# A change to a kernel

A Trainium2 kernel in Tile for eight cores. Each change is traced through the code before it is run; then its result is given, and at the end why.

## The inputs

From the reference program:

~~~python
kernel_name = 'mk_prb_d1_jaxref_r8_142960'
~~~

The reference program's inputs, by name, type and shape, before any split over the cores:

~~~text
L0_attn_x: bfloat16 [8, 1024, 128]
L0_attn_qkv_w: bfloat16 [128, 384]
L0_attn_qkv_b: bfloat16 [384]
L0_attn_gate_w: bfloat16 [128, 128]
L0_attn_gate_b: bfloat16 [128]
L0_attn_ln_g: bfloat16 [128]
L0_attn_ln_b: bfloat16 [128]
L0_ffn_router_w: bfloat16 [8, 128]
L0_ffn_router_b: bfloat16 [8]
L0_ffn_temperature: bfloat16 [1]
L0_ffn_wg: bfloat16 [8, 128, 256]
L0_ffn_wp: bfloat16 [8, 128, 256]
L0_ffn_wo: bfloat16 [8, 256, 128]
~~~

## The kernel

This version passes the check below.

~~~python
import math
from concourse import mybir
from concourse.libnrt import PhysicalAddress, get_dma_mask_from_physical, logical_to_physical_core_id
F32 = mybir.dt.float32
BF16 = mybir.dt.bfloat16
AF = mybir.ActivationFunctionType
ALU = mybir.AluOpType
AX = mybir.AxisListType
LN_EPS = 1e-5
DEN_EPS = 1e-6
GATE_EPS = 1e-8
def _core(arm, rank):
    logical = arm.logical - arm.logical % 8 + rank
    return PhysicalAddress.from_phys(logical_to_physical_core_id(logical, arm.node_id_4), node_id=arm.node_id_4)
def input_shard_spec():
    return {"L0_attn_x": (("core_a", "core_b", "hbm"), None, None)}
def kernel(tc, ins, outs):
    nc = tc.nc
    x_d = ins["L0_attn_x"]
    out = outs[0]
    T, D, E, FF, J = 1024, 128, 8, 256, 8
    with tc.sbuf_pool(name="const", bufs=1) as cp, tc.sbuf_pool(name="work", bufs=2) as wp, \
            tc.sbuf_pool(name="small", bufs=1) as sp, \
            tc.psum_pool(name="psm", bufs=6) as psm, tc.psum_pool(name="pso", bufs=1) as pso:
        def med(name, shape, dt=F32):
            return psm.tile(shape, dt, tag="m", name=name)
        def rtr(name, shape, dt=F32):
            return pso.tile(shape, dt, tag="o1", name=name)
        x_nat = cp.tile([128, J, D], BF16, name="x_nat")
        xs_src = x_d[0].rearrange("(c p i) d -> p c (i d)", p=128, i=2)
        xv = x_nat[:].rearrange("p (c i) d -> p c (i d)", i=2)
        vec = cp.tile([32, 128], BF16, name="vec")
        rbt = cp.tile([128, 16], BF16, name="rbt")
        wqkv = cp.tile([128, 512], BF16, name="wqkv")
        vec2 = cp.tile([32, 128], BF16, name="vec2")
        row = cp.tile([1, 256], BF16, name="row")
        qb = ins["L0_attn_qkv_b"]
        vlg = cp.tile([1, 128], BF16, name="vlg")
        wg = cp.tile([128, E, FF], BF16, name="wg")
        wgs = ins["L0_ffn_wg"].rearrange("e d f -> d e f")
        nc.sync.dma_start(out=xv[:, 0:2, :], in_=xs_src[:, 0:2, :])
        nc.sync.dma_start(out=vec[0:8, :], in_=ins["L0_ffn_router_w"][:, :])
        nc.sync.dma_start(out=xv[:, 2:4, :], in_=xs_src[:, 2:4, :])
        nc.sync.dma_start(out=rbt[:, 8:9], in_=ins["L0_ffn_temperature"][:].unsqueeze(0).to_broadcast([128, 1]))
        nc.sync.dma_start(out=vlg[:, :], in_=ins["L0_attn_ln_g"][:].unsqueeze(0))
        nc.sync.dma_start(out=wqkv[:, 0:384], in_=ins["L0_attn_qkv_w"][:, :])
        nc.sync.dma_start(out=wqkv[:, 384:512], in_=ins["L0_attn_gate_w"][:, :])
        nc.sync.dma_start(out=rbt[:, 0:8], in_=ins["L0_ffn_router_b"][:].unsqueeze(0).to_broadcast([128, 8]))
        nc.sync.dma_start(out=vec2[0:1, :], in_=ins["L0_attn_ln_b"][:].unsqueeze(0))
        nc.sync.dma_start(out=vec2[1:2, :], in_=ins["L0_attn_gate_b"][:].unsqueeze(0))
        nc.sync.dma_start(out=vec2[2:5, :], in_=qb.rearrange("(a d) -> a d", a=3))
        nc.sync.dma_start(out=row[0:1, :], in_=qb[128:384].unsqueeze(0))
        wpj = cp.tile([128, E, FF], BF16, name="wpj")
        wo = cp.tile([128, E, 2, D], BF16, name="wo")
        wps = ins["L0_ffn_wp"].rearrange("e d f -> d e f")
        wos = ins["L0_ffn_wo"].rearrange("e (c p) d -> p e c d", p=128)
        for dst, src in ((wg, wgs), (wpj, wps), (wo, wos)):
            for h in range(2):
                s = slice(4 * h, 4 * h + 4)
                nc.sync.dma_start(out=dst[:, s], in_=src[:, s])
        def smt(name, shape, dt=F32):
            return sp.tile(shape, dt, name=name)
        identf = cp.tile([128, 128], F32, name="identf")
        ident = cp.tile([128, 128], BF16, name="ident")
        warm = cp.tile([128, 512], BF16, name="warm")
        mask = cp.tile([128, 2, 2, 128], BF16, name="mask")
        ones = cp.tile([128, 512], BF16, name="ones")
        onesf = cp.tile([128, 128], F32, name="onesf")
        onesd = cp.tile([128, 128], BF16, name="onesd")
        vaug = cp.tile([128, J, D + 1], BF16, name="vaug")
        cst = cp.tile([128, 4], F32, name="cst")
        dmy = cp.tile([128, 1], F32, name="dmy")
        V, A, G, PE = nc.vector, nc.scalar, nc.gpsimd, nc.tensor
        H = [slice(0, 512), slice(512, 1024)]
        brow = smt("brow", [128, 256], BF16)
        def bj(a):
            return a.unsqueeze(2).to_broadcast([128, J, E])
        def be(a):
            return a.unsqueeze(1).to_broadcast([128, J, E])
        ET = mybir.EngineType
        order = tc.manual_schedule(engines={ET.PE, ET.Activation, ET.DVE, ET.Pool})
        order.__enter__()
        V.memset(ident[:], 1.0)
        G.affine_select(out=ident[:], in_=ident[:], compare_op=ALU.is_equal, fill=0.0, base=0,
                        pattern=[[-1, 128]], channel_multiplier=1)
        V.memset(warm[:], 0.0)
        V.memset(cst[:, 0:1], LN_EPS)
        V.memset(cst[:, 1:2], LN_EPS * LN_EPS)
        V.memset(cst[:, 2:3], math.log(2.0))
        A.activation(out=dmy[:], in_=cst[:, 0:1], func=AF.Sqrt)
        warm_ps = pso.tile([128, 512], F32, tag="o1", name="warm_ps")
        for _ in range(4):
            PE.matmul(out=warm_ps[:], lhsT=warm[:, 0:128], rhs=warm[:], start=True, stop=True)
        V.memset(onesd[:], 1.0 / D)
        V.memset(onesf[:], 1.0)
        V.memset(vaug[:, :, D:D + 1], 1.0)
        V.memset(ones[:], 1.0)
        G.memset(brow[:], 0.0)
        V.tensor_copy(out=identf[:], in_=ident[:])
        G.memset(mask[:], 1.0)
        G.affine_select(out=mask[:], in_=mask[:], compare_op=ALU.is_ge, fill=0.0, base=0,
                        pattern=[[0, 2], [0, 2], [1, 128]], channel_multiplier=-1)
        G.affine_select(out=mask[:, 1, 0, :], in_=mask[:, 1, 0, :], compare_op=ALU.is_ge, fill=0.0, base=-1,
                        pattern=[[1, 128]], channel_multiplier=-1)
        st = smt("st", [128, J, 6])
        xrT = cp.tile([128, J, 128], BF16, name="xrT")
        pv = rtr("pv", [128, 8], BF16)
        PE.transpose(out=pv[:], in_=vec[0:8, :], identity=ident[0:8, 0:8])
        mu, var, dm = smt("mu", [128, J]), smt("var", [128, J]), smt("dm", [128, J])
        rwT, itemp, wc = smt("rwT", [128, 8], BF16), smt("itemp", [128, 1]), smt("wc", [128, 8])
        w3, bT = smt("w3", [128, 24], BF16), smt("bT", [128, 8])
        raw_ps = {}
        def raw_t(h):
            pt = med("pt", [128, 4, 128], BF16)
            for jj in range(4):
                PE.transpose(out=pt[:, jj, :], in_=x_nat[:, 4 * h + jj, :], identity=ident[:])
            raw_ps[h] = pt
        def raw_t_copy(h):
            A.copy(out=xrT[:, 4 * h:4 * h + 4, :], in_=raw_ps[h][:])
        def bn(j):
            V.bn_stats(out=st[:, j, :], in_=x_nat[:, j, :])
        def warmup(n):
            wt = med("warm_t", [128, 512])
            for _ in range(n):
                PE.matmul(out=wt[:], lhsT=warm[:, 0:128], rhs=warm[:], start=True, stop=True)
        sqs, rstd, s2, ms2 = smt("sqs", [128, 2, J]), smt("rstd", [128, J]), smt("s2", [128, J]), smt("ms2", [128, J])
        xn2 = cp.tile([128, J, D], BF16, name="xn2")
        xnT = cp.tile([128, T], BF16, name="xnT")
        lngc, cols, lnb = smt("lngc", [128, 1]), smt("cols", [128, 8]), smt("lnb", [128, 1], BF16)
        wqs, pws = smt("wqs", [128, 512], BF16), smt("pws", [128, 8])
        HJ = [slice(0, 4), slice(4, 8)]
        def var1(h):
            V.tensor_tensor(out=dm[:, HJ[h]], in0=st[:, HJ[h], 1], in1=st[:, HJ[h], 4], op=ALU.subtract)
            V.tensor_tensor(out=var[:, HJ[h]], in0=st[:, HJ[h], 2], in1=st[:, HJ[h], 5], op=ALU.add)
        def var2(h):
            V.scalar_tensor_tensor(out=dm[:, HJ[h]], in0=dm[:, HJ[h]], scalar=0.25, in1=dm[:, HJ[h]],
                                   op0=ALU.mult, op1=ALU.mult)
        def var3(h):
            V.scalar_tensor_tensor(out=var[:, HJ[h]], in0=var[:, HJ[h]], scalar=1.0 / D, in1=dm[:, HJ[h]],
                                   op0=ALU.mult, op1=ALU.add)
        def sqrt2(h):
            A.activation(out=sqs[:, 1, HJ[h]], in_=var[:, HJ[h]], func=AF.Sqrt, bias=cst[:, 1:2], scale=1.0 + LN_EPS)
        def s2_step(h):
            V.reciprocal(out=s2[:, HJ[h]], in_=sqs[:, 1, HJ[h]])
        def mu_step(h):
            G.tensor_tensor(out=mu[:, HJ[h]], in0=st[:, HJ[h], 1], in1=st[:, HJ[h], 4], op=ALU.add)
        def ms2_step(h):
            V.scalar_tensor_tensor(out=ms2[:, HJ[h]], in0=mu[:, HJ[h]], scalar=-0.5, in1=s2[:, HJ[h]],
                                   op0=ALU.mult, op1=ALU.mult)
        def xn2_step(eng, j):
            eng.tensor_scalar(out=xn2[:, j, :], in0=x_nat[:, j, :], scalar1=s2[:, j:j + 1],
                              scalar2=ms2[:, j:j + 1], op0=ALU.mult, op1=ALU.add)
        def mm_xnT(h):
            pt = med("pt", [128, 512], BF16)
            for jj in range(4):
                PE.transpose(out=pt[:, jj * 128:(jj + 1) * 128], in_=xn2[:, 4 * h + jj, :], identity=ident[:])
            return pt
        bcol = smt("bcol", [128, 4])
        qT = cp.tile([128, T], BF16, name="qT")
        kT = cp.tile([128, T], BF16, name="kT")
        th = cp.tile([128, T], F32, name="th")
        kk = cp.tile([128, T], F32, name="kk")
        ek = cp.tile([128, T], F32, name="ek")
        eqx = cp.tile([128, T], F32, name="eqx")
        qpos = cp.tile([128, 512], F32, name="qpos")
        pgs, pks, pqs, pvs = {}, {}, {}, {}
        def mm_gate(h):
            pgs[h] = med("pg", [128, 512])
            PE.matmul(out=pgs[h][:], lhsT=wqs[:, 384:512], rhs=xnT[:, H[h]], start=True, stop=True)
        def mm_k(h):
            pks[h] = med("pk", [128, 512])
            PE.matmul(out=pks[h][:], lhsT=wqs[:, 128:256], rhs=xnT[:, H[h]], start=True, stop=False)
            PE.matmul(out=pks[h][:], lhsT=brow[:, 0:128], rhs=ones[:], start=False, stop=True)
        def mm_q(h):
            pqs[h] = pso.tile([128, 512], F32, tag="o0", name="pq1") if h else med("pq", [128, 512])
            PE.matmul(out=pqs[h][:], lhsT=wqs[:, 0:128], rhs=xnT[:, H[h]], start=True, stop=True)
        def mm_v(h):
            pvs[h] = med("pvv", [128, 4, 128])
            for jj in range(4):
                j = 4 * h + jj
                o = pvs[h][:, jj, :]
                PE.matmul(out=o, lhsT=xnT[:, j * 128:(j + 1) * 128], rhs=wqs[:, 256:384],
                          start=(jj == 0), stop=False, skip_group_check=True)
                PE.matmul(out=o, lhsT=ones[:, 0:128], rhs=brow[:, 128:256], start=False, stop=(jj == 3),
                          skip_group_check=True)
        def a_tanh(h):
            A.activation(out=th[:, H[h]], in_=pgs[h][:], func=AF.Tanh, scale=0.5, bias=bcol[:, 2:3])
        def v_kk(h):
            V.scalar_tensor_tensor(out=kk[:, H[h]], in0=th[:, H[h]], scalar=1.0, in1=pks[h][:],
                                   op0=ALU.add, op1=ALU.mult)
        def g_mk(h):
            G.tensor_scalar(out=ek[:, H[h]], in0=kk[:, H[h]], scalar1=0.0, scalar2=None, op0=ALU.min)
            G.tensor_scalar(out=kk[:, H[h]], in0=kk[:, H[h]], scalar1=0.0, scalar2=None, op0=ALU.max)
        def a_rk(h):
            A.activation(out=ek[:, H[h]], in_=kk[:, H[h]], func=AF.Relu, scale=-0.5)
        def a_ek(h):
            A.activation(out=ek[:, H[h]], in_=ek[:, H[h]], func=AF.Exp, scale=0.5 if h == 0 else -1.0,
                         bias=cst[:, 2:3])
        def v_kT(h):
            V.scalar_tensor_tensor(out=kT[:, H[h]], in0=kk[:, H[h]], scalar=2.0, in1=ek[:, H[h]],
                                   op0=ALU.add, op1=ALU.max)
        def g_pk(h):
            G.tensor_scalar(out=kk[:, H[h]], in0=kk[:, H[h]], scalar1=0.0, scalar2=None, op0=ALU.max)
        def g_kT(h):
            G.tensor_tensor(out=kT[:, H[h]], in0=kk[:, H[h]], in1=ek[:, H[h]], op=ALU.add)
        def a_rq(h):
            A.activation(out=eqx[:, H[h]], in_=pqs[h][:], func=AF.Relu, scale=-1.0, bias=bcol[:, 0:1])
        def a_eq(h):
            A.activation(out=eqx[:, H[h]], in_=eqx[:, H[h]], func=AF.Exp, scale=-1.0)
        def a_pq(h):
            A.activation(out=qpos[:], in_=pqs[h][:], func=AF.Relu, bias=bcol[:, 3:4])
        def g_qT(h):
            G.tensor_tensor(out=qT[:, H[h]], in0=qpos[:], in1=eqx[:, H[h]], op=ALU.add)
        def v_qT(h):
            V.scalar_tensor_tensor(out=qT[:, H[h]], in0=pqs[h][:], scalar=bcol[:, 1:2], in1=eqx[:, H[h]],
                                   op0=ALU.add, op1=ALU.max)
        def a_v(h):
            A.copy(out=vaug[:, 4 * h:4 * h + 4, 0:D], in_=pvs[h][:])
        rg = cp.tile([128, 2, E, 2, 512], BF16, name="rg")
        pgm = {}
        def mm_g(b, k):
            pgm[b, k] = med("pgm", [128, 512])
            PE.matmul(out=pgm[b, k][:], lhsT=wg[:, k // 2, (k % 2) * 128:(k % 2 + 1) * 128],
                      rhs=xnT[:, H[b]], start=True, stop=True)
        def a_g(b, k):
            A.activation(out=rg[:, b, k // 2, k % 2, :], in_=pgm[b, k][:], func=AF.Relu)
        gq = [(b, k) for b in range(2) for k in range(2 * E)]
        gpos = [0, 0]
        def gm(n):
            for _ in range(n):
                if gpos[0] < len(gq):
                    mm_g(*gq[gpos[0]])
                    gpos[0] += 1
        def ga(n):
            for _ in range(n):
                if gpos[1] < gpos[0]:
                    a_g(*gq[gpos[1]])
                    gpos[1] += 1
        def pje(a):
            return a.rearrange("p j e -> p (j e)")
        def pej(a):
            return a.rearrange("p j e -> p e j")
        raw_t(0)
        A.copy(out=rwT[:], in_=pv[:])
        pw = rtr("pw", [128, 8])
        PE.matmul(out=pw[:], lhsT=onesd[:], rhs=rwT[:], start=True, stop=True)
        A.copy(out=pws[:], in_=pw[:])
        raw_t_copy(0)
        raw_t(1)
        warmup(3)
        for j in range(4):
            bn(j)
        var1(0)
        bn(4)
        var2(0)
        mu_step(0)
        bn(5)
        var3(0)
        sqrt2(0)
        raw_t_copy(1)
        G.tensor_tensor(out=wc[:], in0=rwT[:], in1=pws[:], op=ALU.subtract)
        G.tensor_copy(out=w3[:, 0:8], in_=wc[:])
        G.tensor_tensor(out=wc[:], in0=wc[:], in1=w3[:, 0:8], op=ALU.subtract)
        G.tensor_copy(out=w3[:, 8:16], in_=wc[:])
        G.tensor_tensor(out=w3[:, 16:24], in0=wc[:], in1=w3[:, 8:16], op=ALU.subtract)
        V.tensor_scalar(out=itemp[:], in0=rbt[:, 8:9], scalar1=0.1, scalar2=None, op0=ALU.max)
        bn(6)
        V.reciprocal(out=itemp[:], in_=itemp[:])
        bn(7)
        s2_step(0)
        var1(1)
        ms2_step(0)
        var2(1)
        mu_step(1)
        var3(1)
        xn2_step(V, 1)
        xn2_step(G, 2)
        A.activation(out=xn2[:, 0, :], in_=x_nat[:, 0, :], func=AF.Identity, scale=s2[:, 0:1], bias=ms2[:, 0:1])
        sqrt2(1)
        A.activation(out=sqs[:, 0, :], in_=var[:], func=AF.Sqrt, bias=cst[:, 0:1])
        xn2_step(V, 3)
        pr = pso.tile([128, J, 24], F32, tag="o0", name="pr")
        for j in range(J):
            PE.matmul(out=pr[:, j, :], lhsT=xrT[:, j, :], rhs=w3[:], start=(j == 0), stop=(j == J - 1),
                      skip_group_check=True)
        warmup(3)
        plg = med("plg", [128, 1], BF16)
        PE.transpose(out=plg[:], in_=vlg[0:1, :], identity=ident[0:1, 0:1])
        G.tensor_scalar(out=bT[:], in0=rbt[:, 0:8], scalar1=itemp[:], scalar2=None, op0=ALU.mult)
        A.activation(out=dmy[:], in_=sqs[:, 1, 0:1], func=AF.Exp, scale=0.0)
        px0 = mm_xnT(0)
        prs, sc, rm = smt("prs", [128, J, E]), smt("sc", [128, J, E]), smt("rm", [128, J])
        rsT = smt("rsT", [128, J])
        V.tensor_reduce(out=prs[:], in_=pr[:].rearrange("p j (s e) -> p j e s", s=3), axis=AX.X, op=ALU.add)
        s2_step(1)
        V.reciprocal(out=rstd[:], in_=sqs[:, 0, :])
        ms2_step(1)
        V.tensor_scalar(out=rsT[:], in0=rstd[:], scalar1=itemp[:], scalar2=None, op0=ALU.mult)
        for j in (6, 7):
            xn2_step(G, j)
        V.tensor_tensor(out=sc[:], in0=prs[:], in1=bj(rsT[:]), op=ALU.mult)
        pb = med("pb", [128, 8], BF16)
        PE.transpose(out=pb[:, 0:5], in_=vec2[0:5, :], identity=ident[0:5, 0:5])
        V.tensor_copy(out=lnb[:], in_=pb[:, 0:1])
        V.tensor_copy(out=cols[:, 0:5], in_=pb[:, 0:5])
        pbias = med("pbias", [128, 2])
        PE.matmul(out=pbias[:, 0:1], lhsT=wqkv[:, 0:128], rhs=lnb[:], start=True, stop=False, skip_group_check=True)
        PE.matmul(out=pbias[:, 1:2], lhsT=wqkv[:, 384:512], rhs=lnb[:], start=False, stop=True, skip_group_check=True)
        pbr = pso.tile([1, 256], F32, tag="o0", name="pbr")
        PE.matmul(out=pbr[:], lhsT=lnb[:], rhs=wqkv[:, 128:384], start=True, stop=False)
        PE.matmul(out=pbr[:], lhsT=ones[0:1, 0:1], rhs=row[0:1, :], start=False, stop=True)
        A.copy(out=brow[0:1, :], in_=pbr[:])
        V.tensor_tensor(out=sc[:], in0=sc[:], in1=be(bT[:]), op=ALU.add)
        V.tensor_copy(out=xnT[:, H[0]], in_=px0[:])
        V.tensor_reduce(out=rm[:], in_=sc[:], axis=AX.X, op=ALU.max)
        V.tensor_copy(out=lngc[:], in_=plg[:])
        xn2_step(V, 4)
        warmup(1)
        V.tensor_tensor(out=sc[:], in0=sc[:], in1=bj(rm[:]), op=ALU.subtract)
        xn2_step(V, 5)
        V.tensor_scalar(out=wqs[:], in0=wqkv[:], scalar1=lngc[:], scalar2=None, op0=ALU.mult)
        gm(2)
        pst = rtr("pst", [64, 128])
        PE.transpose(out=pst[:], in_=pje(sc[:]), identity=identf[:])
        px1 = mm_xnT(1)
        mm_gate(0)
        Ex = smt("Ex", [128, J, E])
        m64, cm = smt("m64", [64, 1]), smt("cm", [128, E])
        ga(1)
        A.activation(out=Ex[:], in_=sc[:], func=AF.Exp)
        A.copy(out=xnT[:, H[1]], in_=px1[:])
        V.tensor_reduce(out=m64[:], in_=pst[:], axis=AX.X, op=ALU.max)
        V.tensor_tensor(out=bcol[:, 2:3], in0=pbias[:, 1:2], in1=cols[:, 1:2], op=ALU.add)
        V.tensor_scalar(out=bcol[:, 2:3], in0=bcol[:, 2:3], scalar1=0.5, scalar2=None, op0=ALU.mult)
        V.scalar_tensor_tensor(out=bcol[:, 0:1], in0=pbias[:, 0:1], scalar=-1.0, in1=cols[:, 2:3],
                               op0=ALU.mult, op1=ALU.subtract)
        qf, mr, rs1 = smt("qf", [128, J]), smt("mr", [128, J]), smt("rs1", [128, J])
        base = cp.tile([128, J, D], F32, name="base")
        G.tensor_tensor(out=qf[:], in0=rstd[:], in1=rstd[:], op=ALU.mult)
        G.tensor_tensor(out=mr[:], in0=mu[:], in1=rstd[:], op=ALU.mult)
        G.tensor_scalar(out=rs1[:], in0=rstd[:], scalar1=1.0, scalar2=None, op0=ALU.add)
        G.tensor_tensor(out=qf[:], in0=qf[:], in1=var[:], op=ALU.mult)
        G.tensor_scalar(out=mr[:], in0=mr[:], scalar1=-0.5, scalar2=None, op0=ALU.mult)
        G.tensor_scalar(out=qf[:], in0=qf[:], scalar1=LN_EPS, scalar2=None, op0=ALU.add)
        def g_base0(js):
            for j in js:
                G.tensor_scalar(out=base[:, j, :], in0=x_nat[:, j, :], scalar1=rs1[:, j:j + 1],
                                scalar2=mr[:, j:j + 1], op0=ALU.mult, op1=ALU.add)
        r, rsum, c = smt("r", [128, J]), smt("rsum", [128, J]), smt("c", [128, E])
        K, Q, PP = (smt(n, [128, J, E]) for n in ("K", "Q", "PP"))
        rs, eq, srt = smt("rs", [128, J]), smt("eq", [128, J, E]), smt("srt", [128, J, 8])
        def colsum():
            pc = rtr("pc", [128, J, E])
            PE.matmul(out=pje(pc[:]), lhsT=onesf[:], rhs=pje(PP[:]), start=True, stop=True)
            return pc
        def colnorm(pc):
            V.tensor_reduce(out=c[:], in_=pej(pc[:]), axis=AX.X, op=ALU.add)
            V.reciprocal(out=c[:], in_=c[:])
            V.tensor_tensor(out=Q[:], in0=PP[:], in1=be(c[:]), op=ALU.mult)
        def rownorm():
            V.tensor_reduce(out=rsum[:], in_=Q[:], axis=AX.X, op=ALU.add)
            V.reciprocal(out=r[:], in_=rsum[:])
            V.tensor_tensor(out=PP[:], in0=Q[:], in1=bj(r[:]), op=ALU.mult)
        a_tanh(0)
        pmb = rtr("pmb", [128, J, E])
        PE.matmul(out=pje(pmb[:]), lhsT=m64[:].to_broadcast([64, 128]), rhs=identf[0:64, 0:64], start=True, stop=True)
        gm(1)
        mm_gate(1)
        mm_k(0)
        mm_q(0)
        V.tensor_reduce(out=rsum[:], in_=Ex[:], axis=AX.X, op=ALU.add)
        V.reciprocal(out=r[:], in_=rsum[:])
        V.tensor_scalar(out=bcol[:, 1:2], in0=bcol[:, 0:1], scalar1=-1.0, scalar2=1.0, op0=ALU.mult, op1=ALU.add)
        V.tensor_scalar(out=bcol[:, 3:4], in0=bcol[:, 0:1], scalar1=-1.0, scalar2=None, op0=ALU.mult)
        V.tensor_reduce(out=cm[:], in_=pej(pmb[:]), axis=AX.X, op=ALU.max)
        V.tensor_tensor(out=sc[:], in0=sc[:], in1=be(cm[:]), op=ALU.subtract)
        A.activation(out=K[:], in_=sc[:], func=AF.Exp)
        a_tanh(1)
        ga(1)
        a_rq(0)
        a_eq(0)
        ga(1)
        V.tensor_tensor(out=PP[:], in0=K[:], in1=bj(r[:]), op=ALU.mult)
        pc = colsum()
        v_kk(0)
        g_mk(0)
        gm(1)
        mm_k(1)
        gm(1)
        warmup(1)
        ga(1)
        colnorm(pc)
        rownorm()
        pc = colsum()
        v_kk(1)
        mm_q(1)
        gm(2)
        a_ek(0)
        g_kT(0)
        ga(1)
        a_rk(1)
        a_ek(1)
        ga(2)
        colnorm(pc)
        gm(2)
        rownorm()
        pc = colsum()
        g_pk(1)
        v_qT(0)
        k_nat = cp.tile([128, 6, D], BF16, name="k_nat")
        mm_v(0)
        ga(2)
        mm_v(1)
        gm(1)
        def mm_knat(js):
            ptk = med("ptk", [128, len(js), 128], BF16)
            for n_, j in enumerate(js):
                PE.transpose(out=ptk[:, n_, :], in_=kT[:, j * 128:(j + 1) * 128], identity=ident[:])
            A.copy(out=k_nat[:, js[0]:js[-1] + 1, :], in_=ptk[:])
        ATm = cp.tile([128, 4, 2, 2, 128], BF16, name="ATm")
        att = cp.tile([128, 4, 2, D], F32, name="att")
        pas = {}
        def mm_a(ch):
            pas[ch] = rtr("pa", [128, 2, 256])
            for i in range(2):
                j = 2 * ch + i
                PE.matmul(out=pas[ch][:, i, :], lhsT=kT[:, j * 128:(j + 1) * 128],
                          rhs=qT[:, ch * 256:(ch + 1) * 256], start=(i == 0), stop=(i == 1), skip_group_check=True)
        def v_mask(ch):
            V.tensor_tensor(out=ATm[:, ch].rearrange("p a b t -> p (a b t)"),
                            in0=pas[ch][:].rearrange("p a t -> p (a t)"),
                            in1=mask[:].rearrange("p a b t -> p (a b t)"), op=ALU.mult)
        a_v(0)
        a_v(1)
        mm_knat(range(4))
        colnorm(pc)
        Qq = smt("Qq", [128, J, E])
        G.tensor_tensor(out=Qq[:], in0=Q[:], in1=bj(qf[:]), op=ALU.mult)
        g_kT(1)
        mm_a(0)
        gm(1)
        V.tensor_reduce(out=rs[:], in_=Q[:], axis=AX.X, op=ALU.add)
        for j in range(J):
            V.max(out=srt[:, j, :], in_=Q[:, j, :])
        V.tensor_scalar(out=srt[:, :, 2], in0=rs[:], scalar1=GATE_EPS, scalar2=GATE_EPS, op0=ALU.add, op1=ALU.mult)
        V.tensor_tensor(out=eq[:], in0=Q[:], in1=srt[:, :, 1:2].to_broadcast([128, J, E]), op=ALU.is_ge)
        V.tensor_reduce(out=rs[:], in_=srt[:, :, 0:3], axis=AX.X, op=ALU.add)
        V.tensor_tensor(out=eq[:], in0=Qq[:], in1=eq[:], op=ALU.mult)
        V.reciprocal(out=rs[:], in_=rs[:])
        wgt = smt("wgt", [128, J, E], BF16)
        V.tensor_tensor(out=wgt[:], in0=eq[:], in1=bj(rs[:]), op=ALU.mult)
        wT8 = smt("wT8", [8, T], BF16)
        xg = cp.tile([128, 2, E, 512], BF16, name="xg")
        def w_rows(h):
            pw8 = med("pw8", [8, 512], BF16)
            for jj in range(4):
                PE.transpose(out=pw8[:, jj * 128:(jj + 1) * 128], in_=wgt[:, 4 * h + jj, :], identity=ident[:])
            A.copy(out=wT8[:, H[h]], in_=pw8[:])
        def x_first(e):
            pgb = med("pgb", [128, 512], BF16)
            for j in range(4):
                PE.transpose(out=pgb[:, j * 128:(j + 1) * 128], in_=wgt[:, j, e:e + 1].to_broadcast([128, 128]),
                             identity=ident[:])
            V.tensor_tensor(out=xg[:, 0, e, :], in0=pgb[:], in1=xnT[:, H[0]], op=ALU.mult)
        x_first(0)
        w_rows(0)
        x_first(1)
        x_first(2)
        Gb = cp.tile([128, E, T], BF16, name="Gb")
        every = cp.tile([128, 8, T], BF16, name="every")
        mine2 = cp.tile([128, T], BF16, name="mine")
        mine = mine2[:].rearrange("p (b f) -> p b f", b=2)
        rden = smt("rden", [128, 4, 2])
        po = {}
        po[0] = pso.tile([128, 4, D], F32, tag="o0", name="po0")
        hs, pps, phs, pns = {}, {}, {}, {}
        def via_act(b, k):
            return k % 4 == 3 if b == 0 else k % 2 == 1
        def x_vec(b, e):
            V.tensor_tensor(out=xg[:, b, e, :], in0=xnT[:, H[b]], in1=Gb[:, e, H[b]], op=ALU.mult)
        def x_dma(b, e):
            nc.sync.dma_start(out=Gb[:, e, H[b]],
                              in_=wT8[e:e + 1, H[b]].unsqueeze(1).to_broadcast([1, 128, 512]))
        def x_pool(b, e):
            G.tensor_tensor(out=xg[:, b, e, :], in0=xnT[:, H[b]], in1=Gb[:, e, H[b]], op=ALU.mult)
        def mm_p(b, k):
            pps[b, k] = med("pp", [128, 512])
            PE.matmul(out=pps[b, k][:], lhsT=wpj[:, k // 2, (k % 2) * 128:(k % 2 + 1) * 128], rhs=xg[:, b, k // 2, :],
                      start=True, stop=True)
            if via_act(b, k):
                phs[b, k] = wp.tile([128, 512], BF16, tag="ph", bufs=4, name="ph")
                A.copy(out=phs[b, k][:], in_=pps[b, k][:])
        def h_mul(b, k):
            hs[b, k] = wp.tile([128, 512], BF16, tag="h", bufs=6, name="h")
            src = phs[b, k] if via_act(b, k) else pps[b, k]
            V.tensor_tensor(out=hs[b, k][:], in0=src[:], in1=rg[:, b, k // 2, k % 2, :], op=ALU.mult)
        def mm_o(b, k):
            for jj in range(4):
                PE.matmul(out=po[b][:, jj, :], lhsT=hs[b, k][:, jj * 128:(jj + 1) * 128],
                          rhs=wo[:, k // 2, k % 2, :], start=(k == 0 and jj == 0),
                          stop=(k == 2 * E - 1 and jj == 3), skip_group_check=True)
        def fin(b):
            V.tensor_tensor(out=mine[:, b, :].rearrange("p (j d) -> p j d", j=4), in0=po[b][:],
                            in1=base[:, 4 * b:4 * b + 4, :], op=ALU.add)
        def mm_n(ch):
            pns[ch] = (med if ch % 2 else rtr)("pn", [128, 2, D + 1])
            for i in range(2):
                j = 2 * ch + i
                for ip in range(2):
                    PE.matmul(out=pns[ch][:, i, :], lhsT=ATm[:, ch, ip, i, :], rhs=vaug[:, 2 * ch + ip, :],
                              start=(ip == 0 and i == 0), stop=False, skip_group_check=True)
                if ch:
                    PE.matmul(out=pns[ch][:, i, :], lhsT=qT[:, j * 128:(j + 1) * 128], rhs=S[:, ch - 1, :],
                              start=False, stop=False, skip_group_check=True)
        def v_den(ch):
            V.tensor_scalar(out=rden[:, ch, :], in0=pns[ch][:, :, D], scalar1=2.0 * DEN_EPS, scalar2=None, op0=ALU.add)
        def v_rec(ch):
            V.reciprocal(out=rden[:, ch, :], in_=rden[:, ch, :])
        def v_att(ch):
            V.tensor_tensor(out=att[:, ch], in0=pns[ch][:, :, 0:D],
                            in1=rden[:, ch, :].unsqueeze(2).to_broadcast([128, 2, D]), op=ALU.mult)
        def g_base(ch):
            bs = base[:, 2 * ch:2 * ch + 2, :]
            G.tensor_tensor(out=bs, in0=bs, in1=att[:, ch], op=ALU.add)
        for e in range(3, E):
            x_dma(0, e)
        g_base0(range(8))
        for e in range(3, E):
            x_pool(0, e)
        S = cp.tile([128, 3, D + 1], BF16, name="S")
        pS = med("pS", [128, D + 1])
        def s_step(ch):
            for i in range(2):
                j = 2 * ch + i
                PE.matmul(out=pS[:], lhsT=k_nat[:, j, :], rhs=vaug[:, j, :], start=(j == 0), stop=(j == 5),
                          skip_group_check=True)
            A.copy(out=S[:, ch, :], in_=pS[:])
        mm_p(0, 0)
        mm_p(0, 1)
        a_rq(1)
        a_eq(1)
        ga(1)
        mm_p(0, 2)
        N = 2 * E
        O_AT = {1: [0], 2: [1], 3: []}
        A_AT = {4: 1, 5: 2, 7: 3}
        M_AT = {3: 0, 5: 1, 6: 2, 8: 3}
        N_AT = {9: 0, 10: 1, 12: 2, 14: 3}
        for k in range(N + 2):
            if k + 3 < N:
                mm_p(0, k + 3)
            if k < N:
                gm(1)
            if k - 2 in N_AT:
                v_den(N_AT[k - 2])
            if k < N:
                h_mul(0, k)
                ga(2 if k == 2 else 1)
            if k == 1:
                v_qT(1)
            if k == 4:
                w_rows(1)
                for e in range(E):
                    x_dma(1, e)
                mm_knat(range(4, 6))
            if k in M_AT:
                v_mask(M_AT[k])
            if k - 2 in N_AT:
                v_rec(N_AT[k - 2])
            if k - 3 in N_AT:
                v_att(N_AT[k - 3])
                g_base(N_AT[k - 3])
            if k in (5, 7, 9, 11, 13, 15):
                x_pool(1, (k - 5) // 2)
            if k in (4, 5, 6):
                s_step(k - 4)
            for ko in O_AT.get(k, [k - 2] if k > 3 else []):
                mm_o(0, ko)
            if k in A_AT:
                mm_a(A_AT[k])
            if k in N_AT:
                mm_n(N_AT[k])
        for e in range(6, E):
            x_pool(1, e)
        def xa2(s_, e):
            return 0 < e < E - 1 if s_ else e % 2 == 1
        def mm_p2(s_, e):
            w = slice(s_ * 256, s_ * 256 + 256)
            pps[s_, e] = med("pp", [128, 2, 256])
            for f in range(2):
                PE.matmul(out=pps[s_, e][:, f, :], lhsT=wpj[:, e, f * 128:(f + 1) * 128], rhs=xg[:, 1, e, w],
                          start=(f == 0), stop=(f == 1), skip_group_check=True)
            if xa2(s_, e):
                phs[s_, e] = wp.tile([128, 2, 256], BF16, tag="ph", bufs=4, name="ph")
                A.copy(out=phs[s_, e][:], in_=pps[s_, e][:])
        def h_mul2(s_, e):
            hs[s_, e] = wp.tile([128, 2, 256], BF16, tag="h", bufs=6, name="h")
            src = phs[s_, e] if xa2(s_, e) else pps[s_, e]
            for f in ([slice(0, 1), slice(1, 2)] if (s_, e) == (1, E - 1) else [slice(0, 2)]):
                V.tensor_tensor(out=hs[s_, e][:, f], in0=src[:, f], in1=rg[:, 1, e, f, s_ * 256:s_ * 256 + 256],
                                op=ALU.mult)
        def mm_o2(s_, e):
            for f in range(2):
                for jj in range(2):
                    PE.matmul(out=po2[s_][:, jj, :], lhsT=hs[s_, e][:, f, jj * 128:(jj + 1) * 128],
                              rhs=wo[:, e, f, :], start=(e == 0 and f == 0 and jj == 0),
                              stop=(e == E - 1 and f == 1 and jj == 1), skip_group_check=True)
        def fin2(s_):
            V.tensor_tensor(out=mine[:, 1, s_ * 256:s_ * 256 + 256].rearrange("p (j d) -> p j d", j=2),
                            in0=po2[s_][:], in1=base[:, 4 + 2 * s_:6 + 2 * s_, :], op=ALU.add)
        po2 = {0: pso.tile([128, 2, D], F32, tag="o1", name="po1")}
        seq = [(s_, e) for s_ in range(2) for e in range(E)]
        for i in range(3):
            mm_p2(*seq[i])
        for i in range(len(seq) + 1):
            if i + 3 < len(seq):
                mm_p2(*seq[i + 3])
            gm(2)
            if i < len(seq):
                h_mul2(*seq[i])
            ga(2)
            if i >= 1:
                mm_o2(*seq[i - 1])
            if i == 2:
                fin(0)
                po2[1] = pso.tile([128, 2, D], F32, tag="o0", name="po2")
            if i == E:
                fin2(0)
        fin2(1)
        order.__exit__(None, None, None)
        pieces = [(0, 512), (512, 768), (768, 1024)]
        with tc.collective(replica_groups=[list(range(8))], shared_outs=[every[:]], sems=3) as cc_:
            for arm in tc.SwitchCoreId([ET.Pool, ET.SP], n=128):
                rank = arm.logical % 8
                root = _core(arm, 0)
                masks = [get_dma_mask_from_physical(_core(arm, r_).phys, root.phys) for r_ in range(8)]
                total = sum(bin(m_).count("1") for m_ in masks[1:])
                if rank:
                    for n_, (lo, hi) in enumerate(pieces):
                        cc_.remote_dma(every[:, rank, lo:hi], mine2[:, lo:hi], remote_sem=cc_.sems[n_], pid=root.pnc,
                                       routing_id=root.rid, dma_engine_mask=masks[rank])
                else:
                    cc_.wait_entry_barrier(synchronizes=[every[:]])
                    for n_, (lo, hi) in enumerate(pieces):
                        def rows(a, b_):
                            return out[a:b_, lo:hi, :].rearrange("r (c p i) d -> p r c (i d)", p=128, i=2)
                        c_ = (hi - lo) // 256
                        nc.sync.dma_start(out=rows(0, 1)[:, 0], in_=mine2[:, lo:hi].rearrange("p (c f) -> p c f", c=c_))
                        cc_.wait_inc(cc_.sems[n_], total, acquire=[every[:, :, lo:hi]])
                        if c_ == 1:
                            for a, b_ in ((1, 4), (4, 8)):
                                nc.sync.dma_start(out=rows(a, b_)[:, :, 0, :], in_=every[:, a:b_, lo:hi])
                        else:
                            for rr in range(1, 8):
                                nc.sync.dma_start(out=rows(rr, rr + 1)[:, 0],
                                                  in_=every[:, rr, lo:hi].rearrange("p (c f) -> p c f", c=c_))
~~~

## The check

Each version is built for the chip and then run in the instruction-level simulator with its race detector on. The run must end, and the outputs must be finite and agree with the reference within bounds. A version can fail by a data race, a semaphore race, a deadlock, NaN or inf, wrong values, a read of memory that it has not written, or a refusal by the build. The simulator fills memory that was never written with NaN and refuses most reads of bytes that still belong to an earlier tile. Tile gives a tile its slot at its first write; tiles of one tag take their slots in the order in which the code first writes them, while other ready work may be reordered; a deadlock over slots is found when the kernel is built.

## Change 1, to the kernel above

~~~diff
--- before.py
+++ after.py
@@ -36,8 +36,6 @@
         row = cp.tile([1, 256], BF16, name="row")
         qb = ins["L0_attn_qkv_b"]
         vlg = cp.tile([1, 128], BF16, name="vlg")
-        wg = cp.tile([128, E, FF], BF16, name="wg")
-        wgs = ins["L0_ffn_wg"].rearrange("e d f -> d e f")
         nc.sync.dma_start(out=xv[:, 0:2, :], in_=xs_src[:, 0:2, :])
         nc.sync.dma_start(out=vec[0:8, :], in_=ins["L0_ffn_router_w"][:, :])
         nc.sync.dma_start(out=xv[:, 2:4, :], in_=xs_src[:, 2:4, :])
@@ -50,14 +48,16 @@
         nc.sync.dma_start(out=vec2[1:2, :], in_=ins["L0_attn_gate_b"][:].unsqueeze(0))
         nc.sync.dma_start(out=vec2[2:5, :], in_=qb.rearrange("(a d) -> a d", a=3))
         nc.sync.dma_start(out=row[0:1, :], in_=qb[128:384].unsqueeze(0))
-        wpj = cp.tile([128, E, FF], BF16, name="wpj")
-        wo = cp.tile([128, E, 2, D], BF16, name="wo")
-        wps = ins["L0_ffn_wp"].rearrange("e d f -> d e f")
-        wos = ins["L0_ffn_wo"].rearrange("e (c p) d -> p e c d", p=128)
-        for dst, src in ((wg, wgs), (wpj, wps), (wo, wos)):
-            for h in range(2):
-                s = slice(4 * h, 4 * h + 4)
-                nc.sync.dma_start(out=dst[:, s], in_=src[:, s])
+        wgp = cp.tile([128, 2, 4, 2 * FF], BF16, name="wgp")
+        wos = cp.tile([128, 4, 4, D], BF16, name="wos")
+        for dst, src, n in ((wgp[:, :, :, 0:FF], "L0_ffn_wg", 2), (wgp[:, :, :, FF:2 * FF], "L0_ffn_wp", 2),
+                            (wos[:], "L0_ffn_wo", 4)):
+            for b in range(2):
+                for eh in range(2):
+                    p0 = 32 * (2 * b + eh)
+                    sv = ins[src][4 * eh:4 * eh + 4].rearrange("r (s b g) f -> b g s r f", s=n, b=2)
+                    for s_ in range(n):
+                        nc.sync.dma_start(out=dst[p0:p0 + 32, s_], in_=sv[b][:, s_])
         def smt(name, shape, dt=F32):
             return sp.tile(shape, dt, name=name)
         identf = cp.tile([128, 128], F32, name="identf")
@@ -102,6 +102,17 @@
                         pattern=[[0, 2], [0, 2], [1, 128]], channel_multiplier=-1)
         G.affine_select(out=mask[:, 1, 0, :], in_=mask[:, 1, 0, :], compare_op=ALU.is_ge, fill=0.0, base=-1,
                         pattern=[[1, 128]], channel_multiplier=-1)
+        xz = cp.tile([128, 2, T], BF16, name="xz")
+        G.memset(xz[64:128, 0, :], 0.0)
+        G.memset(xz[0:64, 1, :], 0.0)
+        pat = smt("pat", [128, 32], BF16)
+        G.memset(pat[:], 0.0)
+        for i in range(4):
+            G.affine_select(out=pat[:], in_=pat[:], compare_op=ALU.not_equal, fill=float(16 ** i), base=127 - i,
+                            pattern=[[-4, 32]], channel_multiplier=-1)
+        bsel = smt("bsel", [128, 1])
+        for g_ in range(4):
+            G.memset(bsel[32 * g_:32 * g_ + 32, :], 8.0 * 4369.0 * (g_ % 2))
         st = smt("st", [128, J, 6])
         xrT = cp.tile([128, J, 128], BF16, name="xrT")
         pv = rtr("pv", [128, 8], BF16)
@@ -216,26 +227,10 @@
                                    op0=ALU.add, op1=ALU.max)
         def a_v(h):
             A.copy(out=vaug[:, 4 * h:4 * h + 4, 0:D], in_=pvs[h][:])
-        rg = cp.tile([128, 2, E, 2, 512], BF16, name="rg")
-        pgm = {}
-        def mm_g(b, k):
-            pgm[b, k] = med("pgm", [128, 512])
-            PE.matmul(out=pgm[b, k][:], lhsT=wg[:, k // 2, (k % 2) * 128:(k % 2 + 1) * 128],
-                      rhs=xnT[:, H[b]], start=True, stop=True)
-        def a_g(b, k):
-            A.activation(out=rg[:, b, k // 2, k % 2, :], in_=pgm[b, k][:], func=AF.Relu)
-        gq = [(b, k) for b in range(2) for k in range(2 * E)]
-        gpos = [0, 0]
         def gm(n):
-            for _ in range(n):
-                if gpos[0] < len(gq):
-                    mm_g(*gq[gpos[0]])
-                    gpos[0] += 1
+            warmup(n)
         def ga(n):
-            for _ in range(n):
-                if gpos[1] < gpos[0]:
-                    a_g(*gq[gpos[1]])
-                    gpos[1] += 1
+            pass
         def pje(a):
             return a.rearrange("p j e -> p (j e)")
         def pej(a):
@@ -334,6 +329,9 @@
         V.tensor_scalar(out=bcol[:, 2:3], in0=bcol[:, 2:3], scalar1=0.5, scalar2=None, op0=ALU.mult)
         V.scalar_tensor_tensor(out=bcol[:, 0:1], in0=pbias[:, 0:1], scalar=-1.0, in1=cols[:, 2:3],
                                op0=ALU.mult, op1=ALU.subtract)
+        for h in range(2):
+            for s_ in range(2):
+                nc.sync.dma_start(out=xz[64 * s_:64 * s_ + 64, s_, H[h]], in_=xnT[64 * s_:64 * s_ + 64, H[h]])
         qf, mr, rs1 = smt("qf", [128, J]), smt("mr", [128, J]), smt("rs1", [128, J])
         base = cp.tile([128, J, D], F32, name="base")
         G.tensor_tensor(out=qf[:], in0=rstd[:], in1=rstd[:], op=ALU.mult)
@@ -434,71 +432,69 @@
         a_v(1)
         mm_knat(range(4))
         colnorm(pc)
-        Qq = smt("Qq", [128, J, E])
-        G.tensor_tensor(out=Qq[:], in0=Q[:], in1=bj(qf[:]), op=ALU.mult)
         g_kT(1)
         mm_a(0)
         gm(1)
+        U16 = mybir.dt.uint16
+        idx, idb = smt("idx", [128, J, 8], U16), smt("idb", [128, J, 2], BF16)
+        wgt = smt("wgt", [128, J, 2])
+        tags = cp.tile([128, J, 3, 32], U16, name="tags")
         V.tensor_reduce(out=rs[:], in_=Q[:], axis=AX.X, op=ALU.add)
         for j in range(J):
             V.max(out=srt[:, j, :], in_=Q[:, j, :])
+        for j in range(J):
+            V.max_index(out=idx[:, j, :], in_max=srt[:, j, :], in_values=Q[:, j, :])
+        def tag_set(js):
+            pt = rtr("ptag", [128, len(js), 3, 32])
+            V.tensor_copy(out=idb[:, js[0]:js[-1] + 1, :], in_=idx[:, js[0]:js[-1] + 1, 0:2])
+            for n_, j in enumerate(js):
+                for o_, c_, lo, hi in ((0, 0, 0, 128), (1, 1, 0, 128), (2, 0, 0, 64), (2, 1, 64, 128)):
+                    PE.matmul(out=pt[lo:hi, n_, o_, :], lhsT=idb[:, j, c_:c_ + 1].to_broadcast([128, hi - lo]), rhs=pat[:],
+                              start=(n_ == 0 and o_ == 0), stop=(n_ == len(js) - 1 and hi == 128 and o_ == 2),
+                              skip_group_check=True)
+            V.tensor_scalar(out=tags[:, js[0]:js[-1] + 1].rearrange("p a b c -> p (a b c)"),
+                            in0=pt[:].rearrange("p a b c -> p (a b c)"), scalar1=bsel[:], scalar2=None, op0=ALU.add)
+        tag_set(range(2))
         V.tensor_scalar(out=srt[:, :, 2], in0=rs[:], scalar1=GATE_EPS, scalar2=GATE_EPS, op0=ALU.add, op1=ALU.mult)
-        V.tensor_tensor(out=eq[:], in0=Q[:], in1=srt[:, :, 1:2].to_broadcast([128, J, E]), op=ALU.is_ge)
         V.tensor_reduce(out=rs[:], in_=srt[:, :, 0:3], axis=AX.X, op=ALU.add)
-        V.tensor_tensor(out=eq[:], in0=Qq[:], in1=eq[:], op=ALU.mult)
         V.reciprocal(out=rs[:], in_=rs[:])
-        wgt = smt("wgt", [128, J, E], BF16)
-        V.tensor_tensor(out=wgt[:], in0=eq[:], in1=bj(rs[:]), op=ALU.mult)
-        wT8 = smt("wT8", [8, T], BF16)
-        xg = cp.tile([128, 2, E, 512], BF16, name="xg")
-        def w_rows(h):
-            pw8 = med("pw8", [8, 512], BF16)
-            for jj in range(4):
-                PE.transpose(out=pw8[:, jj * 128:(jj + 1) * 128], in_=wgt[:, 4 * h + jj, :], identity=ident[:])
-            A.copy(out=wT8[:, H[h]], in_=pw8[:])
-        def x_first(e):
-            pgb = med("pgb", [128, 512], BF16)
-            for j in range(4):
-                PE.transpose(out=pgb[:, j * 128:(j + 1) * 128], in_=wgt[:, j, e:e + 1].to_broadcast([128, 128]),
-                             identity=ident[:])
-            V.tensor_tensor(out=xg[:, 0, e, :], in0=pgb[:], in1=xnT[:, H[0]], op=ALU.mult)
-        x_first(0)
-        w_rows(0)
-        x_first(1)
-        x_first(2)
-        Gb = cp.tile([128, E, T], BF16, name="Gb")
+        V.tensor_tensor(out=rs[:], in0=rs[:], in1=qf[:], op=ALU.mult)
+        V.tensor_tensor(out=wgt[:], in0=srt[:, :, 0:2], in1=rs[:].unsqueeze(2).to_broadcast([128, J, 2]), op=ALU.mult)
+        tag_set(range(2, 5))
+        tag_set(range(5, J))
         every = cp.tile([128, 8, T], BF16, name="every")
         mine2 = cp.tile([128, T], BF16, name="mine")
         mine = mine2[:].rearrange("p (b f) -> p b f", b=2)
         rden = smt("rden", [128, 4, 2])
         po = {}
         po[0] = pso.tile([128, 4, D], F32, tag="o0", name="po0")
-        hs, pps, phs, pns = {}, {}, {}, {}
-        def via_act(b, k):
-            return k % 4 == 3 if b == 0 else k % 2 == 1
-        def x_vec(b, e):
-            V.tensor_tensor(out=xg[:, b, e, :], in0=xnT[:, H[b]], in1=Gb[:, e, H[b]], op=ALU.mult)
-        def x_dma(b, e):
-            nc.sync.dma_start(out=Gb[:, e, H[b]],
-                              in_=wT8[e:e + 1, H[b]].unsqueeze(1).to_broadcast([1, 128, 512]))
-        def x_pool(b, e):
-            G.tensor_tensor(out=xg[:, b, e, :], in0=xnT[:, H[b]], in1=Gb[:, e, H[b]], op=ALU.mult)
-        def mm_p(b, k):
-            pps[b, k] = med("pp", [128, 512])
-            PE.matmul(out=pps[b, k][:], lhsT=wpj[:, k // 2, (k % 2) * 128:(k % 2 + 1) * 128], rhs=xg[:, b, k // 2, :],
-                      start=True, stop=True)
-            if via_act(b, k):
-                phs[b, k] = wp.tile([128, 512], BF16, tag="ph", bufs=4, name="ph")
-                A.copy(out=phs[b, k][:], in_=pps[b, k][:])
-        def h_mul(b, k):
-            hs[b, k] = wp.tile([128, 512], BF16, tag="h", bufs=6, name="h")
-            src = phs[b, k] if via_act(b, k) else pps[b, k]
-            V.tensor_tensor(out=hs[b, k][:], in0=src[:], in1=rg[:, b, k // 2, k % 2, :], op=ALU.mult)
-        def mm_o(b, k):
-            for jj in range(4):
-                PE.matmul(out=po[b][:, jj, :], lhsT=hs[b, k][:, jj * 128:(jj + 1) * 128],
-                          rhs=wo[:, k // 2, k % 2, :], start=(k == 0 and jj == 0),
-                          stop=(k == 2 * E - 1 and jj == 3), skip_group_check=True)
+        pns = {}
+        pgp, hT = {}, {}
+        rg = {}
+        def mm_gp(j):
+            for c_ in range(2):
+                pgp[j, c_] = med("pgp", [128, 2 * FF])
+                for s_ in range(2):
+                    PE.matmul_sparse(out=pgp[j, c_][:], lhsT=xz[:, s_, j * 128:(j + 1) * 128], tags=tags[:, j, c_, :],
+                                     rhs=wgp[:, s_], start=(s_ == 0), stop=(s_ == 1))
+        def h_mul(j):
+            rg[j] = wp.tile([128, 4, 2, 64], BF16, tag="h", bufs=3, name="h")
+            for c_ in range(2):
+                t = wp.tile([128, FF], BF16, tag="rg", bufs=4, name="rg")
+                A.activation(out=t[:], in_=pgp[j, c_][:, 0:FF], func=AF.Relu, scale=wgt[:, j, c_:c_ + 1])
+                V.tensor_tensor(out=rg[j][:, :, c_, :], in0=pgp[j, c_][:, FF:2 * FF].rearrange("p (s f) -> p s f", s=4),
+                                in1=t[:].rearrange("p (s f) -> p s f", s=4), op=ALU.mult)
+        def mm_t(j):
+            ph = med("ph", [128, 4, 128], BF16)
+            for s_ in range(4):
+                PE.transpose(out=ph[:, s_, :], in_=rg[j][:, s_].rearrange("p c f -> p (c f)"), identity=ident[:])
+            hT[j] = wp.tile([128, 4, 128], BF16, tag="hT", bufs=3, name="hT")
+            A.copy(out=hT[j][:], in_=ph[:])
+        def mm_o(j):
+            b, jj = (0, j) if j < 4 else (1 + (j - 4) // 2, j % 2)
+            for s_ in range(4):
+                PE.matmul_sparse(out=po[b][:, jj, :], lhsT=hT[j][:, s_, :], tags=tags[:, j, 2, :], rhs=wos[:, s_],
+                                 start=(s_ == 0), stop=(s_ == 3))
         def fin(b):
             V.tensor_tensor(out=mine[:, b, :].rearrange("p (j d) -> p j d", j=4), in0=po[b][:],
                             in1=base[:, 4 * b:4 * b + 4, :], op=ALU.add)
@@ -522,11 +518,7 @@
         def g_base(ch):
             bs = base[:, 2 * ch:2 * ch + 2, :]
             G.tensor_tensor(out=bs, in0=bs, in1=att[:, ch], op=ALU.add)
-        for e in range(3, E):
-            x_dma(0, e)
         g_base0(range(8))
-        for e in range(3, E):
-            x_pool(0, e)
         S = cp.tile([128, 3, D + 1], BF16, name="S")
         pS = med("pS", [128, D + 1])
         def s_step(ch):
@@ -535,97 +527,44 @@
                 PE.matmul(out=pS[:], lhsT=k_nat[:, j, :], rhs=vaug[:, j, :], start=(j == 0), stop=(j == 5),
                           skip_group_check=True)
             A.copy(out=S[:, ch, :], in_=pS[:])
-        mm_p(0, 0)
-        mm_p(0, 1)
         a_rq(1)
         a_eq(1)
-        ga(1)
-        mm_p(0, 2)
-        N = 2 * E
-        O_AT = {1: [0], 2: [1], 3: []}
-        A_AT = {4: 1, 5: 2, 7: 3}
-        M_AT = {3: 0, 5: 1, 6: 2, 8: 3}
-        N_AT = {9: 0, 10: 1, 12: 2, 14: 3}
-        for k in range(N + 2):
-            if k + 3 < N:
-                mm_p(0, k + 3)
-            if k < N:
-                gm(1)
-            if k - 2 in N_AT:
-                v_den(N_AT[k - 2])
-            if k < N:
-                h_mul(0, k)
-                ga(2 if k == 2 else 1)
-            if k == 1:
-                v_qT(1)
-            if k == 4:
-                w_rows(1)
-                for e in range(E):
-                    x_dma(1, e)
-                mm_knat(range(4, 6))
-            if k in M_AT:
-                v_mask(M_AT[k])
-            if k - 2 in N_AT:
-                v_rec(N_AT[k - 2])
-            if k - 3 in N_AT:
-                v_att(N_AT[k - 3])
-                g_base(N_AT[k - 3])
-            if k in (5, 7, 9, 11, 13, 15):
-                x_pool(1, (k - 5) // 2)
-            if k in (4, 5, 6):
-                s_step(k - 4)
-            for ko in O_AT.get(k, [k - 2] if k > 3 else []):
-                mm_o(0, ko)
-            if k in A_AT:
-                mm_a(A_AT[k])
-            if k in N_AT:
-                mm_n(N_AT[k])
-        for e in range(6, E):
-            x_pool(1, e)
-        def xa2(s_, e):
-            return 0 < e < E - 1 if s_ else e % 2 == 1
-        def mm_p2(s_, e):
-            w = slice(s_ * 256, s_ * 256 + 256)
-            pps[s_, e] = med("pp", [128, 2, 256])
-            for f in range(2):
-                PE.matmul(out=pps[s_, e][:, f, :], lhsT=wpj[:, e, f * 128:(f + 1) * 128], rhs=xg[:, 1, e, w],
-                          start=(f == 0), stop=(f == 1), skip_group_check=True)
-            if xa2(s_, e):
-                phs[s_, e] = wp.tile([128, 2, 256], BF16, tag="ph", bufs=4, name="ph")
-                A.copy(out=phs[s_, e][:], in_=pps[s_, e][:])
-        def h_mul2(s_, e):
-            hs[s_, e] = wp.tile([128, 2, 256], BF16, tag="h", bufs=6, name="h")
-            src = phs[s_, e] if xa2(s_, e) else pps[s_, e]
-            for f in ([slice(0, 1), slice(1, 2)] if (s_, e) == (1, E - 1) else [slice(0, 2)]):
-                V.tensor_tensor(out=hs[s_, e][:, f], in0=src[:, f], in1=rg[:, 1, e, f, s_ * 256:s_ * 256 + 256],
-                                op=ALU.mult)
-        def mm_o2(s_, e):
-            for f in range(2):
-                for jj in range(2):
-                    PE.matmul(out=po2[s_][:, jj, :], lhsT=hs[s_, e][:, f, jj * 128:(jj + 1) * 128],
-                              rhs=wo[:, e, f, :], start=(e == 0 and f == 0 and jj == 0),
-                              stop=(e == E - 1 and f == 1 and jj == 1), skip_group_check=True)
+        v_qT(1)
         def fin2(s_):
             V.tensor_tensor(out=mine[:, 1, s_ * 256:s_ * 256 + 256].rearrange("p (j d) -> p j d", j=2),
-                            in0=po2[s_][:], in1=base[:, 4 + 2 * s_:6 + 2 * s_, :], op=ALU.add)
-        po2 = {0: pso.tile([128, 2, D], F32, tag="o1", name="po1")}
-        seq = [(s_, e) for s_ in range(2) for e in range(E)]
-        for i in range(3):
-            mm_p2(*seq[i])
-        for i in range(len(seq) + 1):
-            if i + 3 < len(seq):
-                mm_p2(*seq[i + 3])
-            gm(2)
-            if i < len(seq):
-                h_mul2(*seq[i])
-            ga(2)
-            if i >= 1:
-                mm_o2(*seq[i - 1])
-            if i == 2:
+                            in0=po[1 + s_][:], in1=base[:, 4 + 2 * s_:6 + 2 * s_, :], op=ALU.add)
+        def attend(ch):
+            v_den(ch)
+            v_rec(ch)
+            v_att(ch)
+            g_base(ch)
+        for i in range(J + 2):
+            if i < J:
+                mm_gp(i)
+                h_mul(i)
+            if i < 4:
+                v_mask(i)
+            if i < 3:
+                mm_a(i + 1)
+            if i == 1:
+                mm_knat(range(4, 6))
+            if 1 <= i <= 3:
+                s_step(i - 1)
+            if 2 <= i <= 5:
+                mm_n(i - 2)
+            if 3 <= i <= 6:
+                attend(i - 3)
+            if i == 6:
+                po[1] = pso.tile([128, 2, D], F32, tag="o1", name="po1")
+            if 1 <= i <= J:
+                mm_t(i - 1)
+            if i >= 2:
+                mm_o(i - 2)
+            if i == 5:
                 fin(0)
-                po2[1] = pso.tile([128, 2, D], F32, tag="o0", name="po2")
-            if i == E:
+            if i == 7:
                 fin2(0)
+                po[2] = pso.tile([128, 2, D], F32, tag="o0", name="po2")
         fin2(1)
         order.__exit__(None, None, None)
         pieces = [(0, 512), (512, 768), (768, 1024)]
~~~

### Trace

1. The diff, in order.
   - `wg`, `wpj`, `wo` go; `wgp` [128,2,4,512] and `wos` [128,4,4,128] come, each filled in 32-partition blocks by SP DMAs.
   - New constants: `xz` [128,2,1024], `pat` [128,32], `bsel` [128,1].
   - `rg`, `mm_g`, `a_g` go; `gm` becomes `warmup` (tag "m") and `ga` becomes empty.
   - Four DMAs copy `xnT` halves into `xz`.
   - `Qq`, `wT8`, `xg`, `Gb` go; `max_index`, `idx`, `idb`, `tags` and `tag_set` come. `tag_set` takes `rtr("ptag")`, tag "o1" of `pso`.
   - `mm_gp`, `h_mul`, `mm_t`, `mm_o` are new or rewritten, `mm_gp` and `mm_o` on `matmul_sparse`.
   - The two final loops become one loop over `i in range(J + 2)`, with `v_mask`, `mm_a`, `mm_n`, `attend`, `fin` replaced in it.

2. Weight layout. `"r (s b g) f -> b g s r f"` with n=2 splits d=128 as 2·2·32; with n=4 it splits FF=256 as 4·2·32. The destination `dst[p0:p0+32, s_]` is [32,4,256] for gate and projection and [32,4,128] for output, and `sv[b][:, s_]` has those shapes. p0 takes 0, 32, 64, 96, so all 128 partitions are written. Per partition `wgp` is 8192 bytes and `wos` 4096, against 3·4096 for the old three. Large tiles `rg`, `xg`, `Gb` leave, so space closes.

3. Tag arithmetic. `pat` receives `16 ** i` where `127 - i - p - 4*col` is zero, so four tokens are packed per column in reverse order. Index at most 7 gives 7·4369 = 30583; `bsel` adds 34952 in odd quadrants; the sum 65535 fits uint16. Powers 1, 16, 256, 4096 and indices 0..7 are exact in bf16, and the matmul accumulates in fp32. A nibble is then 8·b + idx, that is 4·(2b+eh)+r, which matches `p0 = 32 * (2 * b + eh)` and slot r. This is consistent if a nibble selects quadrant and slot. The body of `matmul_sparse` is not printed, and the Trainium skill does not say how it decodes tags.

4. Are unwritten bytes read? `xz[64:128,0]` and `xz[0:64,1]` are memset; `xz[0:64,0]` and `xz[64:128,1]` come by DMA in both halves `H[h]`, placed in the code after both `xnT` halves are written. `idx` is filled for all j before `tag_set`. `srt[:, :, 2]` is overwritten only after `max_index` has been issued, and Tile tracks that write-after-read. Nothing is missing here.

5. PSUM bits inside `tag_set`. The first matmul, n_=0 and o_=0, has start and covers 128 partitions; the rest have no start. The Trainium skill's PSUM page says a `first_mm` clears the whole bank on the written quadrants and later matmuls overwrite where bits are clear. The columns of each n_, o_ are disjoint, and the o_=2 halves 0:64 and 64:128 lie in different quadrants. The widest tile is 3·96·4 = 1152 bytes, inside one bank. The values close; the slot remains to be checked.

6. Slot "o1" has `bufs=1`. Which tile holds it when `ptag` is first written? The unchanged lines before `tag_set` are `g_kT(1)`, `mm_a(0)`, `gm(1)`, and `mm_a` does `pas[ch] = rtr("pa", [128, 2, 256])`. So pa(0) holds o1. Its only reader is `v_mask(0)`: `in0=pas[ch][:]...`. In the new code that call occurs only at `if i < 4: v_mask(i)` in the final loop.

7. `tag_set(range(2))` then does `pt = rtr("ptag", ...)`. Its first PE matmul needs o1, hence must wait for `v_mask(0)` on DVE. The same function issues `V.tensor_scalar(out=tags..., in0=pt...)` on DVE, which needs those matmuls. In DVE code order this tensor_scalar is ahead of `v_mask(0)`, with two further `tag_set` calls and `h_mul(0)` also between.

8. Could `v_mask(0)` run earlier, since its operands are ready? The code is inside `order = tc.manual_schedule(engines={ET.PE, ET.Activation, ET.DVE, ET.Pool})`, left only at `order.__exit__`. DVE is in the set, so its instructions keep the written order; the Trainium skill also describes that engine as strict FIFO. The cycle is: ptag matmul → release of pa(0) → `v_mask(0)` → earlier tags tensor_scalar → ptag matmul. No semaphore value or timing breaks it. In the old code the PSUM tiles written between `mm_a(0)` and `v_mask(0)` were `med` tiles (`pgm`, `pw8`, `pgb`, `pp`) or `po[0]` on o0, and nothing claimed o1.

9. The loop, supposing step 8 were absent. At i=0, `v_mask(0)` frees o1 and `mm_a(1)` takes it. At i=1, `v_mask(1)` then `mm_a(2)`. At i=2, `v_mask(2)`, `mm_a(3)`, then `mm_n(0)`: `(med if ch % 2 else rtr)("pn", ...)` asks for o1 while pa(3) has it. `v_mask(3)` comes at i=3 after `h_mul(3)`, which reads `pgp[3, c_]`; `mm_gp(3)` is behind `mm_n(0)` on PE. That is a second cycle: mm_n(0) → v_mask(3) → h_mul(3) → mm_gp(3) → mm_n(0). The old tables put `v_mask(3)` at k=8 and `mm_n(0)` at k=9, which avoided it.

10. Later o1 users. pn(0) is read by `attend(0)` at i=3, before pn(2) at i=4; `attend(2)` at i=5 precedes `po1`, first written by `mm_o(4)` at i=6. On o0, `fin(0)` at i=5 follows `mm_o(3)` in that trip, and po2 is first written by `mm_o(6)` at i=8. These turn over properly.

11. Remaining operands. `h_mul` gives DVE one PSUM input and one SBUF input. Transposes go to a bf16 tile of 1024 bytes. Pool touches only SBUF. `mm_o` sets start for each jj, clearing bits of earlier columns, but those groups are already complete and the data stays. The collective tail is unchanged and `mine2` is fully written by `fin(0)`, `fin2(0)`, `fin2(1)`. No printed line makes the build refuse an operand; legality of the sparse instruction cannot be settled from these lines.

12. Weighing. The cycle of step 8 is met first and is certain under the fixed engine order; step 9 gives a second one. Both are slot cycles on the single o1 bank, which the build would find before any numbers exist. A refusal of `matmul_sparse` is only a residual possibility. The forecast is a deadlock at the first `ptag` tile.

Verdict before the run: it deadlocks (chance of passing: 3 in 100).

### Result

The version deadlocked.

~~~text
concourse.bass_interp.DeadlockException: Deadlock detected!
Tile ptag_531 (needed by I-533, InstMatmult from kernel.py::452) is waiting for a slot of tag 'o1' of pool 'pso' (bufs=1); all of that tag's slots are held by pa_505.
If the tiles on a line above must be live at the same time, raise bufs= for their tag or give some of them another tag.
Core 0, ins I-534, InstMatmult from kernel.py::452 deadlocked waiting for instruction I-533, InstMatmult from kernel.py::452 to start in instruction I-534
Core 0, ins I-535, InstMatmult from kernel.py::452 deadlocked waiting for instruction I-534, InstMatmult from kernel.py::452 to start in instruction I-535
Core 0, ins I-537, InstMatmult from kernel.py::452 deadlocked waiting for instruction I-535, InstMatmult from kernels/tile_own_0
~~~

## Trying a fix

Steps 6 to 8 found it: `ptag_531` needs the one `o1` slot held by `pa_505`, whose reader `v_mask(0)` follows the tag copies on DVE. That mask must precede `tag_set(range(2))`. Step 9's slip is cured by moving the later score tiles one trip earlier.

~~~diff
--- before.py
+++ after.py
@@ -455,4 +455,5 @@
             V.tensor_scalar(out=tags[:, js[0]:js[-1] + 1].rearrange("p a b c -> p (a b c)"),
                             in0=pt[:].rearrange("p a b c -> p (a b c)"), scalar1=bsel[:], scalar2=None, op0=ALU.add)
+        v_mask(0)
         tag_set(range(2))
         V.tensor_scalar(out=srt[:, :, 2], in0=rs[:], scalar1=GATE_EPS, scalar2=GATE_EPS, op0=ALU.add, op1=ALU.mult)
@@ -463,4 +464,5 @@
         tag_set(range(2, 5))
         tag_set(range(5, J))
+        mm_a(1)
         every = cp.tile([128, 8, T], BF16, name="every")
         mine2 = cp.tile([128, T], BF16, name="mine")
@@ -543,8 +545,8 @@
                 mm_gp(i)
                 h_mul(i)
-            if i < 4:
-                v_mask(i)
             if i < 3:
-                mm_a(i + 1)
+                v_mask(i + 1)
+            if i < 2:
+                mm_a(i + 2)
             if i == 1:
                 mm_knat(range(4, 6))
~~~

`v_mask(0)` frees o1 before the first ptag; the last tags copy frees it for `mm_a(1)`. Masks 1 to 3 then run in trips 0 to 2, so `mm_n(0)` finds pa(3) already read ahead of it in code order. At most pS, one pn and two pgp hold the six m slots. `v_qT(1)` still precedes `mm_a(2)`. The sparse matmuls have not yet run, so their decoding and values remain the main risk. Chance of passing: 72 in 100.

The patched version passed the check.

The pass confirms all three hunks together; none was run alone, nor the patched version on a chip. The patch removes the cycle and gives up no part of the change: `v_mask(0)` and `mm_a(1)` now stand ahead of the loop, and the other masks and scores one trip earlier in it. "That mask must precede" is too strong: giving `ptag` the six-slot tag "m" would also break the first cycle. "At most pS, one pn and two pgp" is false: `ph` and `ptk` use "m" too.

## Why change 1 failed

A tile of a one-slot tag can be written only once the last reader of the slot's holder has run; if that reader stands, in a fixed engine order, behind an instruction that needs the new tile, nothing can proceed. The rule comes from `bufs=1` on `pso` and from `tc.manual_schedule(...)`. In the first kernel the only PSUM tiles first written between `mm_a(0)` and `v_mask(0)` were `med` tiles and `po[0]` on o0, and `v_mask(3)` at k=8 preceded `mm_n(0)` at k=9.

On a chip. The build stops while the instructions are being ordered, so no program exists and nothing reaches a chip.

The trace in hindsight. The forecast was right. Steps 6 to 8 decided it and hold. Step 9's second cycle follows from the printed order but was not run alone; the patched version no longer has it, since `v_mask(3)` now comes before `mm_n(0)` in trip 2. Steps 3 and 11 left tag decoding and the legality of `matmul_sparse` open because its body is not printed; the patched version, which keeps those lines, settles both for this check.

To carry over. When a change adds a user of a one-slot tag under a fixed engine order, find the tile holding the slot and check that its last reader is not queued behind an instruction that needs the new tile; repeat this for every later user of that tag.
